# A change to a kernel

A Trainium2 kernel in raw Bass. Each change is traced through the code before it is run; then its result is given, and at the end why.

## The inputs

The reference program's inputs, by name, type and shape:

~~~text
L0_attn_x: float32 [8, 256, 128]
L0_attn_Wq: float32 [128, 128]
L0_attn_bq: float32 [128]
L0_attn_Wk: float32 [128, 128]
L0_attn_bk: float32 [128]
L0_attn_Wv: float32 [128, 128]
L0_attn_bv: float32 [128]
L0_attn_Wo: float32 [128, 128]
L0_attn_bo: float32 [128]
L0_ffn_gate_w: float32 [16, 128]
L0_ffn_w1: float32 [16, 128, 512]
L0_ffn_w2: float32 [16, 512, 128]
L1_attn_Wq: float32 [128, 128]
L1_attn_bq: float32 [128]
L1_attn_Wk: float32 [128, 128]
L1_attn_bk: float32 [128]
L1_attn_Wv: float32 [128, 128]
L1_attn_bv: float32 [128]
L1_attn_Wo: float32 [128, 128]
L1_attn_bo: float32 [128]
L1_ffn_W1: float32 [128, 512]
L1_ffn_b1: float32 [512]
L1_ffn_W2: float32 [512, 128]
L1_ffn_b2: float32 [128]
~~~

## The kernel

This version passes the check below. Parts that the changes do not touch are left out, as marked.

~~~python
from contextlib import ExitStack
import concourse.bass as bass
from concourse import mybir
F32 = mybir.dt.float32
BF16 = mybir.dt.bfloat16
U32 = mybir.dt.uint32
ALU = mybir.AluOpType
ACT = mybir.ActivationFunctionType
AX_X = mybir.AxisListType.X
P = 128
BATCH, SEQ, DM = 8, 256, 128
HEADS = 16
HD = DM // HEADS
HV = HD + 1
TILES = BATCH * SEQ // P
TOKENS = TILES * P
CH = 4
CHUNKS = TILES // CH
CT = CH * P
KT = SEQ // P
GROUPS = 4
JH = HEADS // GROUPS
ITERS = BATCH * GROUPS
VW = JH * HV
TOPU = 27
ROUNDS = 4
MASKED = 1024.0
SCALE = HD ** -0.5
EPS = 1e-5
NEG = -3.0e38
EXPERTS, HID = 16, 512
HC = HID // P
CAP = 160
CAPH = CAP // 2
SLOTS = EXPERTS * CAP
RING = 8
XB = 4
ER = TILES * EXPERTS
PARTS = 3
STACK = PARTS * PARTS * HD
def build(nc, x, w0, bqk0, bv0, bo0, gate, w1, w2, w5, bqk1, bv1, bo1, ffw1, ffb1, ffw2, ffb2,
          ident_d, neg_ident_d, hmask_d, cos_d, sin_d, triu_d, rev_d, spill_d, out):
    with ExitStack() as ctx:
        def sb(name, shape, dt=F32):
            return ctx.enter_context(nc.sbuf_tensor(name, shape, dt))
        def sem(name):
            return ctx.enter_context(nc.semaphore(name))
        def pair(name):
            return [sem(f"{name}0"), sem(f"{name}1")]
        dispatched = nc.dram_tensor("dispatched", (SLOTS + TOKENS, DM), F32, kind="Internal").ap()
        parts_d = nc.dram_tensor("parts_d", (BATCH, 2, PARTS, HD, HEADS * SEQ), BF16, kind="Internal").ap()
        expert_out = nc.dram_tensor("expert_out", (SLOTS, DM), F32, kind="Internal").ap()
# ... lines 53 to 115 left out
        ps = ctx.enter_context(nc.psum_tensor("ps", [P, 8, 512], F32))
# ... lines 117 to 172 left out
        def ps_T(m):
            return ps[:, m % 2, :]
        ps_out, ps_down = ps[:, 2, :], ps[:, 3, :]
        def ps_logits(c):
            return ps[:, 4 + c % 2, 0:CH * EXPERTS]
        ps_scores0 = ps[:, 2:4, :].rearrange("p a (b n) -> p (a b) n", b=KT)
        def ps_scores(hp):
            return ps[:, 2 * hp:2 * hp + 2, :].rearrange("p a (b n) -> p (a b) n", b=KT)
        ps_o = ps[:, 6, 0:SEQ]
        ps_ctx = ps[:, 7, 0:SEQ]
        def staggered(a, b):
            order = [(a, 0), (a, 1)] + [e for c in range(2, CHUNKS) for e in ((a, c), (b, c - 2))]
            return order + [(b, CHUNKS - 2), (b, CHUNKS - 1)]
# ... lines 186 to 189 left out
        AT = {e: m for m, e in enumerate(IN0 + OUT0 + IN1 + OUT1)}
        NORMS = {"qkv0": 0, "gates": 1, "qkv1": 2, "mlp": 3}
        @block.sync
        def _(sp):
# ... lines 194 to 213 left out
            def load_rows(i, s):
                e0 = i * RING + s * XB
                sp.dma_start(xg[:, s], dispatched[bass.ds(e0 * CAP, XB * CAP), :].rearrange("(a p) d -> p a d", p=CAPH))\
                    .then_inc(xg_in[s], 16)
            def store_rows(i, r):
                e = i * RING + r
                sp.wait_ge(y_saved, i * RING + r + 1)
                sp.dma_start(expert_out[bass.ds(e * CAP, CAP), :].rearrange("(a p) d -> p a d", p=CAPH), y_sb[:, r])\
                    .then_inc(y_out, 16)
# ... lines 223 to 231 left out
            for c in range(CHUNKS):
                sp.wait_ge(part_made, PARTS * (c + 1))
                for b in (2 * c, 2 * c + 1):
                    for a in range(PARTS):
                        for i in range(2):
                            sp.dma_start(parts_d[b, i, a].rearrange("d (h t) -> h d t", h=HEADS),
                                         parts[c % 2][:, a, i, b % 2 * SEQ:(b % 2 + 1) * SEQ]).then_inc(parts_out, 16)
                    sp.wait_ge(parts_out, 16 * 2 * PARTS * (b + 1))
                    if b >= 2:
                        sp.wait_ge(scores_done[1], 2 * GROUPS * (b - 1))
                    if b:
                        sp.wait_ge(stack_in, 16 * 4 * b)
                    rows = b % 2 * 2 * HEADS
                    for a in range(PARTS):
                        sp.dma_start(stack[a * STACK // PARTS:(a + 1) * STACK // PARTS, rows:rows + HEADS, :],
                                     parts_d[b, 0, a].unsqueeze(0).to_broadcast([PARTS, HD, HEADS * SEQ])).then_inc(stack_in, 16)
                    sp.dma_start(stack[0:STACK, rows + HEADS:rows + 2 * HEADS, :],
                                 parts_d[b, 1].rearrange("a d n -> (a d) n").unsqueeze(0).to_broadcast([PARTS, PARTS * HD, HEADS * SEQ]))\
                        .then_inc(stack_in, 16)
            with sp.Fori(0, CHUNKS) as c:
                sp.wait_ge(added, c + 1)
                sp.dma_start(out.rearrange("b (t p) d -> p (b t) d", p=P)[:, bass.ds(c * CH, CH), :],
# ... lines 254 to 256 left out
        def _(pool):
# ... lines 258 to 260 left out
            def rstd(n, c):
                pool.wait_ge(ln_step, (CH + 1) * (n * CHUNKS + c + 1))
                if n == 0 and c == 0:
                    pool.wait_ge(setup_done, 1)
                cs = slice(c * CH, (c + 1) * CH)
                nc.gpsimd.tensor_tensor(ln_rstd[:, cs], ln_ve[:, cs], neg_half[:, cs], ALU.pow).then_inc(rstd_done, 1)
            def add_bias(n, c, bias):
                pool.wait_ge(normed, CH * (n * CHUNKS + c + 1))
                xs = x_sb[:, c * CH:(c + 1) * CH, :]
                nc.gpsimd.tensor_tensor(xs, xs, bias[:].unsqueeze(1).to_broadcast([P, CH, DM]), ALU.add).then_inc(bias_added, 1)
            def spread(dst, i, it, hp):
                b, g = it // GROUPS, it % GROUPS
                src = qk_all[:, i, bass.ds(b * SEQ, SEQ)].unsqueeze(1).to_broadcast([P, 2, SEQ])
                m = hmask[:, bass.ds(g * JH + 2 * hp, 2)].unsqueeze(2).to_broadcast([P, 2, SEQ])
                return nc.gpsimd.tensor_tensor(dst[:, 2 * hp:2 * hp + 2, :], src, m, ALU.mult)
            def stage_q(it, hp):
                if it is not first:
                    pool.wait_ge(scores_done[0], 2 * it + hp - 1)
                spread(q_st, 0, it, hp).then_inc(q_staged[0], 1)
            def stack_row(it):
                return it // GROUPS % 2 * (2 * HEADS) + it % GROUPS * JH
            def stage_stacked(it, hp):
                if hp == 0:
                    pool.wait_ge(stack_in, 16 * 4 * (it // GROUPS + 1))
                if it is not first:
                    pool.wait_ge(scores_done[1], 2 * it + hp - 1)
                nc.gpsimd.tensor_copy(q_parts[:, 2 * hp:2 * hp + 2, :], stack[:, bass.ds(stack_row(it) + 2 * hp, 2), :])\
                    .then_inc(q_staged[1], 1)
            def leave(c, a):
                pool.wait_ge(part_made, PARTS * c + a + 1)
                whole = qk_all[:, :, c * CT:(c + 1) * CT] if a == 0 else left
                nc.gpsimd.tensor_tensor(left, whole, parts[c % 2][:, a], ALU.subtract).then_inc(left_made, 1)
            def stage_k(it, hp):
                if it is not first:
                    pool.wait_ge(probs_T[0], 2 * (2 * it + hp - 1))
                spread(k_st, 1, it, hp).then_inc(k_staged, 1)
            def masks(it, hp):
                n = 2 * it + hp
                pool.wait_ge(peak_done, n + 1)
                if it is not first:
                    pool.wait_ge(probs_T[0], 2 * (n - 1))
                pool.wait_ge(tops_done, 4 * n + 4)
                pool.sem_inc(mask_go, 1)
                for u in range(4):
                    nc.gpsimd.tensor_scalar(mask[:, hp, u, :], s_sb[:, hp, u, :], top[:, hp, u, TOPU - 1:TOPU], peak[:, hp, u:u + 1],
                                            ALU.is_lt, ALU.add).then_inc(masked, 1)
            def stage_v(L, it):
                b, g = it // GROUPS, it % GROUPS
                if it is not first:
                    pool.wait_ge(pv_done[L], 2 * it)
                nc.gpsimd.tensor_copy(
                    v_st[:, :, :, 0:HV],
                    v_all[:, bass.ds(b * KT, KT), bass.ds(g, 1), :].rearrange("p t a (j d) -> p t (a j) d", d=HV),
                ).then_inc(v_staged[L], 1)
            first = 0
            def serve0():
                pool.wait_ge(q_saved[0], CHUNKS)
                pool.wait_ge(k_saved[0], CHUNKS)
                pool.wait_ge(v_saved[0], TILES)
                pool.wait_ge(setup_done, 3)
                def step(it, values, following):
                    for hp in range(2):
                        if following is not None:
                            stage_q(following, hp)
                        stage_k(it, hp)
                        if values is not None and hp == 0:
                            stage_v(0, values)
                        masks(it, hp)
                stage_q(first, 0)
                stage_q(first, 1)
                step(first, None, 1)
                step(1, first, 2)
                with pool.Fori(2, ITERS - 1) as it:
                    step(it, it - 1, it + 1)
                step(ITERS - 1, ITERS - 2, None)
                stage_v(0, ITERS - 1)
            def serve1():
                pool.wait_ge(q_saved[1], CHUNKS)
                pool.wait_ge(v_saved[1], TILES)
                def step(it, values):
                    stage_stacked(it, 0)
                    stage_stacked(it, 1)
                    if values is not None:
                        stage_v(1, values)
                step(first, None)
                step(1, first)
                done = 2
                for c in range(1, CHUNKS):
                    for a in range(PARTS):
                        step(done + a, done + a - 1)
                        if a < PARTS - 1:
                            leave(c, a)
                    end = ITERS if c == CHUNKS - 1 else c * ITERS // CHUNKS
                    with pool.Fori(done + PARTS, end) as it:
                        step(it, it - 1)
                    done = end
                stage_v(1, ITERS - 1)
            for c in range(CHUNKS):
                rstd(0, c)
            pool.wait_ge(consts_in, 16 * 7)
            for c in range(CHUNKS):
                add_bias(0, c, bo_b[0])
            serve0()
            for c in range(CHUNKS):
                rstd(1, c)
            pool.wait_ge(zeroed, 16)
            pool.wait_ge(slots_ready, 2)
            for t in range(TILES):
                pool.indirect_dma_start(dispatched[:, :], bass.IndirectOffsetOnAxis(slot_idx[:, t:t + 1], 0),
                                        xn_all[:, t, :], None).then_inc(scattered, 16)
            for r in range(RING):
                pool.wait_ge(ey_done, r + 1)
                pool.dma_start(w1_ring[:, r], w1[RING + r]).then_inc(w_again[r], 16)
                pool.dma_start(w2_ring[:, r], w2[RING + r].rearrange("(c p) d -> p c d", p=P)).then_inc(w_again[r], 16)
            pool.wait_ge(y_out, 16 * EXPERTS)
            pool.wait_ge(scattered, 16 * TILES)
            for t in range(TILES):
                pool.indirect_dma_start(xn_all[:, t, :], None, expert_out[:, :],
                                        bass.IndirectOffsetOnAxis(back_idx[:, t:t + 1], 0)).then_inc(gathered[t // CH], 16)
            for c in range(CHUNKS):
                rstd(2, c)
            pool.wait_ge(late_in, 16 * 6)
            for c in range(CHUNKS):
                add_bias(2, c, bo_b[1])
                if c == 1:
                    for a in range(PARTS - 1):
                        leave(0, a)
            serve1()
            pool.wait_ge(ff_in, 16 * 4)
            for c in range(CHUNKS):
                rstd(3, c)
                if c:
                    add_bias(3, c - 1, ffb2_b)
            add_bias(3, CHUNKS - 1, ffb2_b)
        @block.scalar
        def _(act):
            def save_rowsT(use, c):
                m = AT[use, c]
                act.wait_ge(rows_T, m + 1)
                nc.scalar.activation(rowsT[:, m % 2, :], ps_T(m), ACT.Copy).then_inc(rowsT_saved, 1)
            def save_q(c):
                act.wait_ge(proj_done[0], 3 * c + 1)
                nc.scalar.activation(qk_all[:, 0, c * CT:(c + 1) * CT], ps_q, ACT.Identity, bias=bqk[0][:, 0:1]).then_inc(q_saved[0], 1)
            def save_rope_q(c):
                if c:
                    act.wait_ge(q_saved[1], c)
                for i, p in enumerate((ps_q, ps_qr)):
                    act.wait_ge(proj_done[1], 5 * c + 1 + i)
                    nc.scalar.activation(rope_t[:, i, 0, :], p, ACT.Identity, bias=bqk[1][:, 2 * i:2 * i + 1]).then_inc(rope_q, 1)
            def part(c, a):
                if a == 0:
                    act.wait_ge(q_saved[1], c + 1)
                    act.wait_ge(k_saved[1], c + 1)
                    if c >= 2:
                        act.wait_ge(parts_out, 16 * 4 * PARTS * (c - 1))
                else:
                    act.wait_ge(left_made, (PARTS - 1) * c + a)
                whole = qk_all[:, :, c * CT:(c + 1) * CT] if a == 0 else left
                nc.scalar.activation(parts[c % 2][:, a], whole, ACT.Copy).then_inc(part_made, 1)
            def save_logits(c):
                act.wait_ge(logits_done, c + 1)
                nc.scalar.activation(logits[:, c * CH:(c + 1) * CH, :], ps_logits(c).rearrange("p (t e) -> p t e", e=EXPERTS),
                                     ACT.Copy).then_inc(logits_saved, 1)
            def save_hidden(c):
                for i in range(2):
                    act.wait_ge(h_done, HC * c + i + 1)
                    nc.scalar.activation(hT[:, c % 2, i, :], ps[:, 4 + i, :], ACT.Relu, bias=ffb1_sb[:, i:i + 1]).then_inc(h_saved_a, 1)
            after = {"qkv0": save_q, "gates": save_logits, "qkv1": save_rope_q, "mlp": save_hidden}
            def walk(entries):
                save_rowsT(*entries[0])
                for e, following in zip(entries, entries[1:] + [None]):
                    if following:
                        save_rowsT(*following)
                    if e[0] in after:
                        after[e[0]](e[1])
                    if e == ("qkv1", 1):
                        for a in range(PARTS):
                            part(0, a)
            def exps(L, it, hp):
                n = 2 * it + hp
                act.wait_ge(neg_done[L], n + 1)
                if it is not first:
                    act.wait_ge(probs_T[L], 2 * (2 * it + hp - 2) + 2)
                src = ps_scores(hp)
                for u in range(4):
                    nc.scalar.activation(e_sb[:, hp, u, :], src[:, u, :], ACT.Exp,
                                         bias=negm[:, hp, u:u + 1], scale=SCALE).then_inc(exp_done[L], 1)
            def save_scores(it, hp):
                act.wait_ge(scores_done[0], 2 * it + hp + 1)
                if it is not first:
                    act.wait_ge(masked, 4 * (2 * it + hp - 1))
                nc.scalar.activation(s_sb[:, hp], ps_scores0, ACT.Copy).then_inc(scores_saved, 1)
            def top_exps(it, hp):
                n = 2 * it + hp
                for jj in range(2):
                    act.wait_ge(probs_T[0], 2 * n + jj + 1)
                    if it is not first:
                        act.wait_ge(pv_done[0], n - 1)
                    nc.scalar.activation(pt_sb[:, hp, jj].rearrange("p a n -> p (a n)"), ps[:, 4 + jj, :], ACT.Exp, scale=SCALE)\
                        .then_inc(pt_done[0], 1)
            def attention0():
                for hp in range(2):
                    save_scores(first, hp)
                save_scores(1, 0)
                top_exps(first, 0)
                save_scores(1, 1)
                top_exps(first, 1)
                with act.Fori(2, ITERS) as it:
                    save_scores(it, 0)
                    top_exps(it - 1, 0)
                    save_ot(0, it - 2)
                    save_scores(it, 1)
                    top_exps(it - 1, 1)
                top_exps(ITERS - 1, 0)
                save_ot(0, ITERS - 2)
                top_exps(ITERS - 1, 1)
                save_ot(0, ITERS - 1)
            def save_pt(it, hp):
                n = 2 * it + hp
                act.wait_ge(probs_T[1], 2 * n + 1)
                if it is not first:
                    act.wait_ge(pv_done[1], n - 1)
                nc.scalar.activation(pt_sb[:, hp, 0].rearrange("p a n -> p (a n)"), ps[:, 4, :], ACT.Copy).then_inc(pt_done[1], 1)
            def save_ot(L, it):
                act.wait_ge(pv_done[L], 2 * it + 2)
                if it is not first:
                    act.wait_ge(ctx_T[L], it)
                nc.scalar.activation(ot_sb[:], ps_o, ACT.Copy).then_inc(ot_saved[L], 1)
            first = 0
            def attention1():
                def step(it, prev):
                    exps(1, it, 0)
                    if prev is not None:
                        save_pt(prev, 1)
                    exps(1, it, 1)
                    save_pt(it, 0)
                    if prev is not None:
                        save_ot(1, prev)
                step(first, None)
                step(1, first)
                done = 2
                for c in range(1, CHUNKS):
                    for a in range(PARTS):
                        step(done + a, done + a - 1)
                        part(c, a)
                    end = ITERS if c == CHUNKS - 1 else c * ITERS // CHUNKS
                    with act.Fori(done + PARTS, end) as it:
                        step(it, it - 1)
                    done = end
                save_pt(ITERS - 1, 1)
                save_ot(1, ITERS - 1)
            act.wait_ge(consts_in, 16 * 7)
            walk(IN0)
            attention0()
            walk(OUT0)
            act.wait_ge(rstep, 2)
            nc.scalar.activation(rt[:, 1], rt[:, 0], ACT.Exp).then_inc(gate_exp, 1)
            def save_y(e):
                act.wait_ge(ey_done, e + 1)
                if e >= RING:
                    act.wait_ge(y_out, 16 * (e - RING + 1))
                nc.scalar.activation(y_sb[:, e % RING].rearrange("p a d -> p (a d)"),
                                     ps[0:CAPH, 6 + e % 2, 0:2 * DM], ACT.Copy).then_inc(y_saved, 1)
            for e in range(EXPERTS):
                act.wait_ge(xe_T, e + 1)
                if e >= 2:
                    act.wait_ge(eh_done, 2 * (e - 2) + 2)
                nc.scalar.activation(xeT[:, e % 2, :], ps[:, e % 2, 0:CAP], ACT.Copy).then_inc(xeT_done, 1)
                if e >= 2:
                    save_y(e - 2)
            save_y(EXPERTS - 2)
            save_y(EXPERTS - 1)
            act.wait_ge(late_in, 16 * 6)
            walk(IN1)
            attention1()
            act.wait_ge(ff_in, 16 * 4)
            walk(OUT1)
        @block.tensor
        def _(pe):
            first = 0
            def turn_rows(use, c):
                m = AT[use, c]
                if use in NORMS:
                    pe.wait_ge(normed, CH * (NORMS[use] * CHUNKS + c + 1))
                if m >= 2:
                    pe.wait_ge(rowsT_saved, m - 1)
                for t in range(CH):
                    mm = nc.tensor.transpose(ps_T(m)[:, t * P:(t + 1) * P], xn_all[:, c * CH + t, :], ident[:])
                mm.then_inc(rows_T, 1)
            def qkv(L, c, rT, tile):
                w = wqkvo[L]
                if c:
                    pe.wait_ge(q_saved[L], c)
                    pe.wait_ge(k_saved[L], c)
                    pe.wait_ge(v_saved[L], CH * c)
                nc.tensor.matmul(ps_q, w[:, 0, :], rT, start=True, stop=True).then_inc(proj_done[L], 1)
                if L == 1:
                    nc.tensor.matmul(ps_qr, w[:, 4, :], rT, start=True, stop=True).then_inc(proj_done[L], 1)
                nc.tensor.matmul(ps_k, w[:, 1, :], rT, start=True, stop=True).then_inc(proj_done[L], 1)
                if L == 1:
                    nc.tensor.matmul(ps_kr, w[:, 5, :], rT, start=True, stop=True).then_inc(proj_done[L], 1)
                for t in range(CH):
                    mm = nc.tensor.matmul(ps_v[:, t * P:(t + 1) * P], tile(t), w[:, 2, :], start=True, stop=True)
                mm.then_inc(proj_done[L], 1)
            def project(L, c, tile):
                if c:
                    pe.wait_ge(res_done[L], c)
                for t in range(CH):
                    mm = nc.tensor.matmul(ps_out[:, t * P:(t + 1) * P], tile(t), wqkvo[L][:, 3, :], start=True, stop=True)
                mm.then_inc(out_done[L], 1)
            def gates(c, tile):
                if c >= 2:
                    pe.wait_ge(logits_saved, c - 1)
                for t in range(CH):
                    mm = nc.tensor.matmul(ps_logits(c)[:, t * EXPERTS:(t + 1) * EXPERTS], tile(t), gate_sb[:], start=True, stop=True)
                mm.then_inc(logits_done, 1)
            def mlp(c, rT):
                for i in range(HC):
                    if c:
                        pe.wait_ge(h_saved_a if i < 2 else h_saved_v, 2 * c)
                    nc.tensor.matmul(ps[:, 4 + i, :], ffw1_sb[:, i * P:(i + 1) * P], rT, start=True, stop=True).then_inc(h_done, 1)
                if c:
                    mlp_down(c - 1)
                if c == CHUNKS - 1:
                    mlp_down(c)
            def mlp_down(c):
                pe.wait_ge(h_saved_a, 2 * c + 2)
                pe.wait_ge(h_saved_v, 2 * c + 2)
                if c:
                    pe.wait_ge(added, c)
                for t in range(CH):
                    for i in range(HC):
                        mm = nc.tensor.matmul(ps_down[:, t * P:(t + 1) * P], hT[:, c % 2, i, t * P:(t + 1) * P], ffw2_sb[:, i, :],
                                              start=(i == 0), stop=(i == HC - 1))
                mm.then_inc(ff_done, 1)
# ... lines 596 to 599 left out
                def tile(t):
                    return rT[:, t * P:(t + 1) * P]
# ... lines 602 to 609 left out
            def walk(entries):
                turn_rows(*entries[0])
                for e, following in zip(entries, entries[1:] + [None]):
                    if following:
                        turn_rows(*following)
                    product(*e)
            def scores(L, it, hp):
                pe.wait_ge(q_staged[L], 2 * it + hp + 1)
                if L == 0:
                    if not (it is first and hp == 0):
                        pe.wait_ge(scores_saved, 2 * it + hp)
                    dst = ps_scores0
                else:
                    if it is not first:
                        pe.wait_ge(exp_done[1], 4 * (2 * it + hp - 1))
                    dst = ps_scores(hp)
                b = it // GROUPS
                for jj in range(2):
                    if L == 0:
                        q, k = q_st, qk_all[:, 1, bass.ds(b * SEQ, SEQ)]
                    else:
                        q = q_parts
                        k = stack[:, bass.ds(b % 2 * (2 * HEADS) + HEADS + it % GROUPS * JH + 2 * hp + jj, 1), :].rearrange("p a n -> p (a n)")
                    for qt in range(KT):
                        mm = nc.tensor.matmul(dst[:, 2 * jj + qt, :], q[:, 2 * hp + jj, qt * P:(qt + 1) * P], k, start=True, stop=True)
                mm.then_inc(scores_done[L], 1)
            def masked_scores(it, hp):
# ... lines 637 to 639 left out
                for jj in range(2):
                    if not (it is first and hp == 0):
                        pe.wait_ge(pt_done[0], 2 * n + jj - 1)
                    pe.wait_ge(masked, 4 * n + 2 * jj + 2)
# ... lines 644 to 650 left out
                    mm.then_inc(probs_T[0], 1)
            def turn(L, it, hp):
                n = 2 * it + hp
                for jj in range(2):
                    pe.wait_ge(exp_done[L], 4 * n + 2 * jj + 2)
                    if not (it is first and hp == 0):
                        pe.wait_ge(pt_done_v if jj else pt_done[1], n)
                    for kt in range(KT):
                        for qt in range(KT):
                            mm = nc.tensor.transpose(ps[:, 4 + jj, kt * SEQ + qt * P:kt * SEQ + (qt + 1) * P],
                                                     e_sb[:, hp, 2 * jj + qt, kt * P:(kt + 1) * P], ident[:])
                    mm.then_inc(probs_T[L], 1)
            def sum_values(L, it, hp):
                n = 2 * it + hp
                if hp == 0:
                    pe.wait_ge(v_staged[L], it + 1)
                    if it is not first:
                        pe.wait_ge(ot_saved[L], it)
                if L == 0:
                    pe.wait_ge(pt_done[0], 2 * n + 2)
                else:
                    pe.wait_ge(pt_done[1], n + 1)
                    pe.wait_ge(pt_done_v, n + 1)
                for kt in range(KT):
                    for jj in range(2):
                        j = 2 * hp + jj
                        mm = nc.tensor.matmul(ps_o[32 * j:32 * j + 32, :], v_st[:, kt, j, :], pt_sb[:, hp, jj, kt, :],
                                              start=(kt == 0), stop=(kt == KT - 1), skip_group_check=True)
                mm.then_inc(pv_done[L], 1)
            def turn_back(L, it):
                pe.wait_ge(ot_saved[L], it + 1)
                if it is not first:
                    pe.wait_ge(ctx_done[L], it)
                for qt in range(KT):
                    mm = nc.tensor.transpose(ps_ctx[:, qt * P:(qt + 1) * P], ot_sb[:, qt * P:(qt + 1) * P], ident[:])
                mm.then_inc(ctx_T[L], 1)
            def attention0():
                scores(0, first, 0)
                scores(0, first, 1)
                scores(0, 1, 0)
                masked_scores(first, 0)
                scores(0, 1, 1)
                masked_scores(first, 1)
                sum_values(0, first, 0)
                with pe.Fori(2, ITERS) as it:
                    scores(0, it, 0)
                    masked_scores(it - 1, 0)
                    sum_values(0, it - 2, 1)
                    scores(0, it, 1)
                    masked_scores(it - 1, 1)
                    sum_values(0, it - 1, 0)
                    turn_back(0, it - 2)
                masked_scores(ITERS - 1, 0)
                sum_values(0, ITERS - 2, 1)
                masked_scores(ITERS - 1, 1)
                sum_values(0, ITERS - 1, 0)
                turn_back(0, ITERS - 2)
                sum_values(0, ITERS - 1, 1)
                turn_back(0, ITERS - 1)
            def attention1():
                L = 1
                scores(L, first, 0)
                scores(L, first, 1)
                turn(L, first, 0)
                scores(L, 1, 0)
                turn(L, first, 1)
                sum_values(L, first, 0)
                scores(L, 1, 1)
                turn(L, 1, 0)
                sum_values(L, first, 1)
                with pe.Fori(2, ITERS) as it:
                    scores(L, it, 0)
                    turn(L, it - 1, 1)
                    turn_back(L, it - 2)
                    sum_values(L, it - 1, 0)
                    scores(L, it, 1)
                    turn(L, it, 0)
                    sum_values(L, it - 1, 1)
                turn(L, ITERS - 1, 1)
                turn_back(L, ITERS - 2)
                sum_values(L, ITERS - 1, 0)
                sum_values(L, ITERS - 1, 1)
                turn_back(L, ITERS - 1)
            pe.wait_ge(consts_in, 16 * 7)
            walk(IN0)
            pe.wait_ge(q_saved[0], CHUNKS)
            pe.wait_ge(k_saved[0], CHUNKS)
            pe.wait_ge(v_saved[0], TILES)
            attention0()
            pe.wait_ge(route_in, 16 * 4)
            pe.wait_ge(ctx_done[0], ITERS)
            walk(OUT0)
            pe.wait_ge(mask_done, 1)
            pe.wait_ge(setup_dve, 3)
            flat = mask_b[:].rearrange("p t e -> p (t e)")
            nc.tensor.matmul(ps[:, 6, 0:ER], triu_b[:], flat, start=True, stop=False, skip_group_check=True)
            for t in range(1, TILES):
                mm = nc.tensor.matmul(ps[:, 6, t * EXPERTS:ER], ones_b[:], flat[:, 0:ER - t * EXPERTS], start=False,
                                      stop=(t == TILES - 1), skip_group_check=True)
            mm.then_inc(cum_done, 1)
            def expert_rows(e):
                s = (e // XB) % 2
                pe.wait_ge(xg_in[s], 16 * (e // RING + 1))
                if e >= 2:
                    pe.wait_ge(xeT_done, e - 1)
                for a in range(2):
                    mm = nc.tensor.transpose(ps[:, e % 2, a * CAPH:(a + 1) * CAPH], xg[:, s, 2 * (e % XB) + a, :], ident[0:CAPH, 0:CAPH])
                mm.then_inc(xe_T, 1)
            def expert_up(e):
                r = e % RING
                pe.wait_ge(w_in[r] if e < RING else w_again[r], 32)
                pe.wait_ge(xeT_done, e + 1)
                if e >= 2:
                    pe.wait_ge(relu_done, 2 * (e - 2) + 2)
                for bank in range(2):
                    for i in range(2):
                        c = 2 * bank + i
                        mm = nc.tensor.matmul(ps[:, 2 + 2 * (e % 2) + bank, i * CAP:(i + 1) * CAP],
                                              w1_ring[:, r, c * P:(c + 1) * P], xeT[:, e % 2, :], start=True, stop=True)
                    mm.then_inc(eh_done, 1)
            def expert_down(e):
                pe.wait_ge(relu_done, 2 * e + 2)
                if e >= 2:
                    pe.wait_ge(y_saved, e - 1)
                for a in range(2):
                    for c in range(HC):
                        mm = nc.tensor.matmul(ps[0:CAPH, 6 + e % 2, a * DM:(a + 1) * DM], ehT[:, e % 2, c, a * CAPH:(a + 1) * CAPH],
                                              w2_ring[:, e % RING, c, :], start=(c == 0), stop=(c == HC - 1))
                mm.then_inc(ey_done, 1)
            pe.wait_ge(logits_saved, CHUNKS)
            pe.wait_ge(slots_ready, 2)
            expert_rows(0)
            for e in range(EXPERTS):
                if e + 1 < EXPERTS:
                    expert_rows(e + 1)
                expert_up(e)
                if e:
                    expert_down(e - 1)
            expert_down(EXPERTS - 1)
            pe.wait_ge(relu_done, 2 * EXPERTS)
            pe.wait_ge(y_saved, EXPERTS)
            pe.wait_ge(late_in, 16 * 6)
# ... lines 793 to 801 left out
        def _(dve):
            first = 0
            def row_stats(n, c):
                for t in range(c * CH, (c + 1) * CH):
                    last = nc.vector.bn_stats(stats[:, t, :], x_sb[:, t, :])
                last.then_inc(stats_done, 1)
                dve.wait_ge(stats_done, n * CHUNKS + c + 1)
                for t in range(c * CH, (c + 1) * CH):
                    nc.vector.bn_aggr(ln_mv[:, t, :], stats[:, t, :]).then_inc(ln_step, 1)
                dve.wait_ge(ln_step, (CH + 1) * (n * CHUNKS + c) + CH)
                cs = slice(c * CH, (c + 1) * CH)
                nc.vector.tensor_scalar(ln_ve[:, cs], ln_mv[:, cs, 1], EPS, None, ALU.add).then_inc(ln_step, 1)
            def normalize(n, c):
                dve.wait_ge(rstd_done, n * CHUNKS + c + 1)
                for t in range(c * CH, (c + 1) * CH):
                    nc.vector.tensor_scalar(xn_all[:, t, :], x_sb[:, t, :], ln_mv[:, t, 0:1], ln_rstd[:, t:t + 1],
                                            ALU.subtract, ALU.mult).then_inc(normed, 1)
            def save_v(L, c, count):
                dve.wait_ge(proj_done[L], count)
                for t in range(CH):
                    dst = v_all[:, c * CH + t].rearrange("p g (j d) -> p g j d", d=HV)[:, :, :, 0:HD]
                    nc.vector.tensor_tensor(dst, ps_v[:, t * P:(t + 1) * P].rearrange("p (g j d) -> p g j d", g=GROUPS, j=JH),
                                            bv_b[L][:].rearrange("p (g j d) -> p g j d", g=GROUPS, j=JH), ALU.add).then_inc(v_saved[L], 1)
            def save_kv0(c):
                dve.wait_ge(proj_done[0], 3 * c + 2)
                nc.vector.tensor_scalar(qk_all[:, 1, c * CT:(c + 1) * CT], ps_k, bqk[0][:, 1:2], None, ALU.add).then_inc(k_saved[0], 1)
                save_v(0, c, 3 * c + 3)
            def save_qkv1(c):
                for i, p in enumerate((ps_k, ps_kr)):
                    dve.wait_ge(proj_done[1], 5 * c + 3 + i)
                    nc.vector.tensor_scalar(rope_t[:, i, 1, :], p, bqk[1][:, 2 * i + 1:2 * i + 2], None, ALU.add).then_inc(rope_step, 1)
                save_v(1, c, 5 * c + 5)
                dve.wait_ge(rope_q, 2 * c + 2)
                dve.wait_ge(rope_step, 6 * c + 2)
                for i, f in enumerate((cos_t, sin_t)):
                    nc.vector.tensor_tensor(rope_t[:, i], rope_t[:, i], f[:].unsqueeze(1).to_broadcast([P, 2, CT]), ALU.mult).then_inc(rope_step, 2)
                dve.wait_ge(rope_step, 6 * c + 6)
                nc.vector.tensor_tensor(qk_all[:, 1, c * CT:(c + 1) * CT], rope_t[:, 0, 1, :], rope_t[:, 1, 1, :], ALU.add).then_inc(k_saved[1], 1)
                nc.vector.tensor_tensor(qk_all[:, 0, c * CT:(c + 1) * CT], rope_t[:, 0, 0, :], rope_t[:, 1, 0, :], ALU.add).then_inc(q_saved[1], 1)
            def top_half(it, hp):
                n = 2 * it + hp
                dve.wait_ge(scores_saved, n + 1)
                if it is not first:
                    dve.wait_ge(masked, 4 * (n - 1))
                dve.sem_inc(top_step, 1)
                k = 1
                for r in range(ROUNDS):
                    src = rest if r else s_sb[:, hp]
                    last = r == ROUNDS - 1
                    for u in range(4):
                        if r:
                            dve.wait_ge(top_step, k - 3 + u * last)
                        nc.vector.max(top[:, hp, u, 8 * r:8 * r + 8], src[:, u, :]).then_inc(tops_done if last else top_step, 1)
                        k += not last
                    if r == 0:
                        dve.wait_ge(top_step, k)
                        nc.vector.tensor_scalar(peak[:, hp], top[:, hp, :, 0], 1 / MASKED, None, ALU.mult).then_inc(peak_done, 1)
                    if not last:
                        for u in range(4):
                            dve.wait_ge(top_step, k - 3)
                            nc.vector.match_replace(rest[:, u, :], top[:, hp, u, 8 * r:8 * r + 8], src[:, u, :], NEG).then_inc(top_step, 1)
                            k += 1
                dve.wait_ge(top_step, k)
                dve.sem_clear(top_step)
            def max_half(it, hp):
                s = ps_scores(hp)
                dve.wait_ge(scores_done[1], 2 * it + hp + 1)
                nc.vector.tensor_reduce(row_max[:, :, hp], s, AX_X, ALU.max).then_inc(max_done, 1)
                dve.wait_ge(max_done, 2 * it + hp + 1)
                nc.vector.tensor_scalar(negm[:, hp, :], row_max[:, :, hp], -SCALE, None, ALU.mult).then_inc(neg_done[1], 1)
            def contexts(L, it):
                b, g = it // GROUPS, it % GROUPS
                dve.wait_ge(ctx_T[L], it + 1)
                v = ps_ctx.rearrange("p (q j d) -> p q j d", q=KT, j=JH)
                nc.vector.reciprocal(recip[:], v[:, :, :, HD]).then_inc(recip_done[L], 1)
                dve.wait_ge(recip_done[L], it + 1)
                dst = xn_all[:, bass.ds(b * KT, KT), bass.ds(g * JH * HD, JH * HD)].rearrange("p q (j d) -> p q j d", d=HD)
                nc.vector.tensor_tensor(dst, v[:, :, :, 0:HD], recip[:].unsqueeze(3).to_broadcast([P, KT, JH, HD]), ALU.mult)\
                    .then_inc(ctx_done[L], 1)
            def attention0():
                for it in range(3):
                    top_half(it, 0)
                    top_half(it, 1)
                with dve.Fori(3, ITERS) as it:
                    top_half(it, 0)
                    contexts(0, it - 3)
                    top_half(it, 1)
                for it in range(ITERS - 3, ITERS):
                    contexts(0, it)
            def save_pt(it, hp):
                n = 2 * it + hp
                dve.wait_ge(probs_T[1], 2 * n + 2)
                if it is not first:
                    dve.wait_ge(pv_done[1], n - 1)
                nc.vector.tensor_copy(pt_sb[:, hp, 1].rearrange("p a n -> p (a n)"), ps[:, 5, :]).then_inc(pt_done_v, 1)
            def attention1():
                max_half(first, 0)
                max_half(first, 1)
                save_pt(first, 0)
                max_half(1, 0)
                save_pt(first, 1)
                max_half(1, 1)
                save_pt(1, 0)
                with dve.Fori(2, ITERS) as it:
                    max_half(it, 0)
                    save_pt(it - 1, 1)
                    contexts(1, it - 2)
                    max_half(it, 1)
                    save_pt(it, 0)
                save_pt(ITERS - 1, 1)
                contexts(1, ITERS - 2)
                contexts(1, ITERS - 1)
            def add_attention(L, c):
                dve.wait_ge(bias_added, (L * CHUNKS) + c + 1)
                dve.wait_ge(out_done[L], c + 1)
                xs = x_sb[:, c * CH:(c + 1) * CH, :]
                nc.vector.tensor_tensor(xs, xs, ps_out.rearrange("p (t d) -> p t d", d=DM), ALU.add).then_inc(res_done[L], 1)
                dve.wait_ge(res_done[L], c + 1)
                row_stats(2 * L + 1, c)
            nc.vector.memset(ones_b[:], 1.0).then_inc(setup_dve, 1)
            nc.vector.memset(zero_rows[:], 0.0).then_inc(setup_dve, 1)
            for c in range(CHUNKS + 2):
                if c < CHUNKS:
                    dve.wait_ge(x_in[c], 16)
                    row_stats(0, c)
                if 1 <= c <= CHUNKS:
                    normalize(0, c - 1)
                if c == 1:
                    dve.wait_ge(consts_in, 16 * 7)
                if c >= 2:
                    save_kv0(c - 2)
            attention0()
            dve.wait_ge(route_in, 16 * 4)
            nc.vector.tensor_copy(triu_b[:], triu[:]).then_inc(setup_dve, 1)
            for c in range(CHUNKS):
                add_attention(0, c)
                if c:
                    normalize(1, c - 1)
            normalize(1, CHUNKS - 1)
            steps = [0]
            def step(ins):
                ins.then_inc(rstep, 1)
                steps[0] += 1
                dve.wait_ge(rstep, steps[0])
            def col(a):
                return a.unsqueeze(2).to_broadcast([P, TILES, EXPERTS])
            lmax, who, esum, prob, place, keep, slot, tmp, weight = (rs[:, i, :] for i in range(9))
            dve.wait_ge(logits_saved, CHUNKS)
            step(nc.vector.tensor_reduce(lmax, logits[:], AX_X, ALU.max))
            step(nc.vector.tensor_tensor(rt[:, 0], logits[:], col(lmax), ALU.subtract))
            step(nc.vector.tensor_scalar(rt[:, 2], rt[:, 0], 0.0, None, ALU.is_ge))
            step(nc.vector.tensor_tensor(rt[:, 2], rt[:, 2], rev[:], ALU.mult))
            step(nc.vector.tensor_reduce(who, rt[:, 2], AX_X, ALU.max))
            step(nc.vector.tensor_tensor(rt[:, 3], rt[:, 2], col(who), ALU.is_equal))
            nc.vector.tensor_copy(mask_b[:], rt[:, 3]).then_inc(mask_done, 1)
            dve.wait_ge(gate_exp, 1)
            step(nc.vector.tensor_reduce(esum, rt[:, 1], AX_X, ALU.add))
            step(nc.vector.reciprocal(prob, esum))
            dve.wait_ge(cum_done, 1)
            step(nc.vector.tensor_tensor(rt[:, 0], rt[:, 3], ps[:, 6, 0:ER].rearrange("p (t e) -> p t e", e=EXPERTS), ALU.mult))
            step(nc.vector.tensor_reduce(place, rt[:, 0], AX_X, ALU.add))
            step(nc.vector.tensor_scalar(keep, place, float(CAP), None, ALU.is_le))
            step(nc.vector.tensor_scalar(tmp, who, -float(CAP), float(EXPERTS * CAP - 1), ALU.mult, ALU.add))
            step(nc.vector.tensor_tensor(slot, tmp, place, ALU.add))
            step(nc.vector.tensor_tensor(tmp, slot, spill[:], ALU.subtract))
            step(nc.vector.tensor_tensor(tmp, tmp, keep, ALU.mult))
            nc.vector.tensor_tensor(slot_idx[:], tmp, spill[:], ALU.add).then_inc(slots_ready, 1)
            nc.vector.tensor_tensor(back_idx[:], slot, keep, ALU.mult).then_inc(slots_ready, 1)
            step(nc.vector.tensor_tensor(weight, prob, keep, ALU.mult))
            for e in range(EXPERTS):
                for bank in range(2):
# ... lines 973 to 975 left out
                    nc.vector.tensor_scalar(ehT[:, e % 2, 2 * bank:2 * bank + 2, :].rearrange("p c n -> p (c n)"),
                                            ps[:, 2 + 2 * (e % 2) + bank, 0:2 * CAP], 0.0, None, ALU.max).then_inc(relu_done, 1)
            dve.wait_ge(ey_done, EXPERTS)
            nc.vector.memset(ring[STACK // 32 * 32:P], 0.0).then_inc(stack_zeroed, 1)
            def add_moe(c):
                dve.wait_ge(gathered[c], 16 * CH)
                for t in range(c * CH, (c + 1) * CH):
                    nc.vector.scalar_tensor_tensor(out=x_sb[:, t, :], in0=xn_all[:, t, :], scalar=weight[:, t:t + 1], in1=x_sb[:, t, :],
                                                   op0=ALU.mult, op1=ALU.add).then_inc(moe_added, 1)
                dve.wait_ge(moe_added, CH * (c + 1))
                row_stats(2, c)
# ... lines 987 to 997 left out
            def save_hidden(c):
                for i in range(2, HC):
                    dve.wait_ge(h_done, HC * c + i + 1)
                    nc.vector.tensor_scalar(hT[:, c % 2, i, :], ps[:, 4 + i, :], ffb1_sb[:, i:i + 1], 0.0, ALU.add, ALU.max).then_inc(h_saved_v, 1)
            def add_mlp(c):
                dve.wait_ge(bias_added, 2 * CHUNKS + c + 1)
                dve.wait_ge(ff_done, c + 1)
                xs = x_sb[:, c * CH:(c + 1) * CH, :]
                nc.vector.tensor_tensor(xs, xs, ps_down.rearrange("p (t d) -> p t d", d=DM), ALU.add).then_inc(added, 1)
# ... lines 1007 to 1015 left out
def kernel(**inputs):
    import numpy as np
    import concourse.bacc as bacc
    from concourse.bass_utils import run_bass_kernel_spmd
    a = {k: np.asarray(v) for k, v in inputs.items()}
    f32 = np.float32
    swap = np.arange(DM) ^ 1
    def columns(*rows):
        return np.ascontiguousarray(np.stack(rows, axis=1))
    d = np.arange(DM) % HD
    inv_freq = (f32(1.0) / f32(10000.0) ** (np.arange(0, HD, 2, dtype=f32) / f32(HD))).astype(f32)
    angle = (inv_freq[d % (HD // 2)][:, None] * np.tile(np.arange(SEQ, dtype=f32), CT // SEQ)[None, :]).astype(f32)
    sign = np.where(d % 2 == 0, f32(-1), f32(1))[:, None]
    token = np.arange(TILES, dtype=f32)[None, :] * P + np.arange(P, dtype=f32)[:, None]
    arrays = {
        "x": a["L0_attn_x"],
# ... lines 1032 to 1047 left out
        "neg_ident_d": np.eye(P, dtype=f32) * f32(-MASKED),
        "hmask_d": (np.arange(DM)[:, None] // HD == np.arange(HEADS)[None, :]).astype(f32),
        "cos_d": np.cos(angle).astype(f32),
        "sin_d": (sign * np.sin(angle)).astype(f32),
# ... lines 1052 to 1057 left out
    args = {k: nc.dram_tensor(f"in_{k}", v.shape, F32, kind="ExternalInput").ap() for k, v in arrays.items()}
    out = nc.dram_tensor("out_0", (BATCH, SEQ, DM), F32, kind="ExternalOutput").ap()
# ... lines 1060 to 1063 left out
~~~

## The check

Each version is built for the chip and then run in the instruction-level simulator with its race detector on. The run must end, and the outputs must be finite and agree with the reference within bounds. A version can fail by a data race, a semaphore race, a deadlock, NaN or inf, wrong values, a read of memory that it has not written, or a refusal by the build. The simulator fills memory that was never written with NaN and refuses most reads of bytes that still belong to an earlier tile.

## Change 1, to the kernel above

~~~diff
--- before.py
+++ after.py
@@ -488,25 +488,26 @@
                 nc.scalar.activation(ot_sb[:], ps_o, ACT.Copy).then_inc(ot_saved[L], 1)
             first = 0
             def attention1():
-                def step(it, prev):
+                def step(it, prev, before_prev):
+                    if before_prev is not None:
+                        save_ot(1, before_prev)
                     exps(1, it, 0)
                     if prev is not None:
                         save_pt(prev, 1)
                     exps(1, it, 1)
                     save_pt(it, 0)
-                    if prev is not None:
-                        save_ot(1, prev)
-                step(first, None)
-                step(1, first)
+                step(first, None, None)
+                step(1, first, None)
                 done = 2
                 for c in range(1, CHUNKS):
                     for a in range(PARTS):
-                        step(done + a, done + a - 1)
+                        step(done + a, done + a - 1, done + a - 2)
                         part(c, a)
                     end = ITERS if c == CHUNKS - 1 else c * ITERS // CHUNKS
                     with act.Fori(done + PARTS, end) as it:
-                        step(it, it - 1)
+                        step(it, it - 1, it - 2)
                     done = end
+                save_ot(1, ITERS - 2)
                 save_pt(ITERS - 1, 1)
                 save_ot(1, ITERS - 1)
             act.wait_ge(consts_in, 16 * 7)
@@ -708,29 +709,34 @@
                 sum_values(0, ITERS - 1, 1)
                 turn_back(0, ITERS - 1)
             def attention1():
-                L = 1
-                scores(L, first, 0)
-                scores(L, first, 1)
-                turn(L, first, 0)
-                scores(L, 1, 0)
-                turn(L, first, 1)
-                sum_values(L, first, 0)
-                scores(L, 1, 1)
-                turn(L, 1, 0)
-                sum_values(L, first, 1)
-                with pe.Fori(2, ITERS) as it:
-                    scores(L, it, 0)
-                    turn(L, it - 1, 1)
-                    turn_back(L, it - 2)
-                    sum_values(L, it - 1, 0)
-                    scores(L, it, 1)
-                    turn(L, it, 0)
-                    sum_values(L, it - 1, 1)
-                turn(L, ITERS - 1, 1)
-                turn_back(L, ITERS - 2)
-                sum_values(L, ITERS - 1, 0)
-                sum_values(L, ITERS - 1, 1)
-                turn_back(L, ITERS - 1)
+                second, last = 1, ITERS - 1
+                def first_step(it):
+                    scores(1, it, 1)
+                    turn(1, it - 1, 1)
+                    if it is not second:
+                        turn_back(1, it - 2)
+                    sum_values(1, it - 1, 0)
+                def second_step(it):
+                    if it is not last:
+                        scores(1, it + 1, 0)
+                    if it is not first:
+                        sum_values(1, it - 1, 1)
+                    turn(1, it, 0)
+                scores(1, first, 0)
+                scores(1, first, 1)
+                second_step(first)
+                first_step(second)
+                second_step(second)
+                with pe.Fori(2, ITERS - 1) as it:
+                    first_step(it)
+                    second_step(it)
+                first_step(last)
+                second_step(last)
+                turn(1, ITERS - 1, 1)
+                turn_back(1, ITERS - 2)
+                sum_values(1, ITERS - 1, 0)
+                sum_values(1, ITERS - 1, 1)
+                turn_back(1, ITERS - 1)
             pe.wait_ge(consts_in, 16 * 7)
             walk(IN0)
             pe.wait_ge(q_saved[0], CHUNKS)
@@ -897,17 +903,17 @@
             def attention1():
                 max_half(first, 0)
                 max_half(first, 1)
+                max_half(1, 0)
                 save_pt(first, 0)
-                max_half(1, 0)
+                max_half(1, 1)
                 save_pt(first, 1)
-                max_half(1, 1)
-                save_pt(1, 0)
                 with dve.Fori(2, ITERS) as it:
                     max_half(it, 0)
+                    save_pt(it - 1, 0)
+                    max_half(it, 1)
                     save_pt(it - 1, 1)
                     contexts(1, it - 2)
-                    max_half(it, 1)
-                    save_pt(it, 0)
+                save_pt(ITERS - 1, 0)
                 save_pt(ITERS - 1, 1)
                 contexts(1, ITERS - 2)
                 contexts(1, ITERS - 1)
~~~

### Trace

1. The diff, in order.
   - ACT `attention1`: `step` takes `before_prev`. `save_ot(1, it - 2)` now opens the step instead of `save_ot(1, it - 1)` closing it, and one `save_ot` joins the tail. It touches `ot_sb`, bank 6, `pv_done[1]`, `ctx_T[1]`, `ot_saved[1]`.
   - PE `attention1`: rewritten as `first_step` and `second_step`. `scores(1, it + 1, 0)` now comes before `turn(1, it, 0)`, and `sum_values(1, it - 1, 1)` also comes before that turn. It touches banks 0 to 7, `q_staged[1]`, `exp_done[1]`, `scores_done[1]`, `probs_T[1]`, `pt_done[1]`, `pt_done_v`, `v_staged[1]`, `pv_done[1]`, `ot_saved[1]`, `ctx_T[1]`, `ctx_done[1]`.
   - DVE `attention1`: `save_pt` is shifted later relative to `max_half`. It touches banks 0 to 3 and 5, `neg_done[1]`, `pt_done_v`.
   - The Pool program `serve1` is not altered. ITERS = 8 * 4 = 32, CHUNKS = 16 / 4 = 4, PARTS = 3.

2. Engine orders for the first trips, writing (it, hp).
   - PE: scores(0,0), scores(0,1), scores(1,0), turn(0,0), scores(1,1), turn(0,1), sum(0,0), scores(2,0), sum(0,1), turn(1,0). Loop trip 2: scores(2,1), turn(1,1), back(0), sum(1,0), scores(3,0), sum(1,1), turn(2,0).
   - ACT: exps(0,0), exps(0,1), pt(0,0); exps(1,0), pt(0,1), exps(1,1), pt(1,0); then ot(0), exps(2,0), pt(1,1), exps(2,1), pt(2,0), `part(1, 0)`.
   - DVE: max(0,0), max(0,1), max(1,0), pt(0,0), max(1,1), pt(0,1); max(2,0), pt(1,0), max(2,1), pt(1,1), contexts(0).
   - Pool: stacked(0,0), (0,1), (1,0), (1,1), v(0); then stacked(2,0), (2,1), v(1), `leave(1, 0)`, stacked(3,0), (3,1), v(2).

3. Do the `is` tests pick the right branches? `first`, `second` and `last` are the integers 0, 1 and 31, and the prologue and epilogue calls pass those same names. `first_step(second)` skips `turn_back`, `second_step(first)` skips the sum, and `second_step(last)` skips scores. The loop covers 2 to 30, so every scores, turn and sum appears once up to `first_step(last)` and the tail. This is sound.

4. Are the score banks safe with scores running further ahead? scores at n = 2*it + hp waits `exp_done[1] >= 4 * (n - 1)`, which is completion of exps n - 2, the last reader of banks 2*hp and 2*hp+1. exps n - 2 in turn waited on `neg_done`, which follows the `tensor_reduce` of the same banks. Closed for both readers.

5. Are banks 4 and 5 safe with DVE's copy later? turn at n waits `pt_done[1] >= n` for bank 4 and `pt_done_v >= n` for bank 5, so the copies of turn n - 1 are done. For `pt_sb`, each `save_pt` waits `pv_done[1] >= n - 1`, the sum of n - 2. For `e_sb`, exps waits `probs_T[1] >= 2 * (n - 2) + 2`. All three hold whatever the new order.

6. Does `ot_sb` or bank 6 lose protection? sum(it,0) waits `ot_saved[1] >= it`, so bank 6 is not overwritten before it is copied. `save_ot(it)` waits `ctx_T[1] >= it`, so `ot_sb` is not overwritten before the transposes read it. In trip 2, back(0) needs `ot_saved >= 1`. ACT's ot(0) needs `pv_done >= 2`, and sum(0,0) and sum(0,1) are already ahead on PE. No cycle there.

7. Next the start of the wait chain. scores(1,0) needs `exp_done >= 4` and `q_staged >= 3`. Both come, from exps(0,0) and stacked(1,0). turn(0,0) feeds pt(0,0) on ACT and DVE, so turn(0,1) gets its counts of 1. sum(0,0) gets v(0). scores(2,0) needs `exp_done >= 12`, which is exps(1,0), and `q_staged >= 5`, which is stacked(2,0). sum(0,1) and turn(1,0) then pass with both pt counts at 2.

8. Loop trip 2 on PE. scores(2,1), n = 5, needs `exp_done >= 16`, from exps(1,1), and `q_staged >= 6`, from stacked(2,1). turn(1,1), n = 3, needs pt counts of 3, from ACT pt(1,0) and DVE pt(1,0); both wait for turn(1,0), which is done. back(0) passes. sum(1,0) needs `v_staged >= 2`; Pool's `stage_v(1, 1)` waits `pv_done >= 2` and stands before `leave(1, 0)`. So PE reaches scores(3,0).

9. scores(3,0): n = 6, so `pe.wait_ge(q_staged[L], 2 * it + hp + 1)` asks for 7. Does Pool supply the seventh? Stackings for iterations 0, 1 and 2 give six. The seventh is stacked(3,0), in `step(done + a, ...)` with done = 2, a = 1. Between it and the sixth stands `leave(1, 0)`.

10. `leave(1, 0)` runs `pool.wait_ge(part_made, PARTS * c + a + 1)` = 3 + 0 + 1 = 4. `walk` on ACT issues `part(0, a)` three times after `("qkv1", 1)`, giving 3. The fourth is `part(1, 0)`, issued after `step(2, 1, 0)` on ACT. No other line of the ACT block increments `part_made`.

11. That ACT step ends with `save_pt(it, 0)` at it = 2: `act.wait_ge(probs_T[1], 2 * n + 1)` with n = 4, so 9. Each turn adds 2; turns (0,0), (0,1), (1,0), (1,1) give 8. The ninth is turn(2,0), jj = 0, which PE's second_step(2) issues after scores(3,0).

12. Could ACT or PE slip past? Each block's wait sits in program order ahead of the later instructions of its own engine, and the architecture page of the Trainium skill says each engine has its own instruction stream, with engines synchronizing only through semaphores. So PE holds at `q_staged >= 7`, Pool at `part_made >= 4`, ACT at `probs_T >= 9`. The three form a closed ring. In the old order turn(2,0) stood in trip 2 before scores(3,0) in trip 3, so the ninth count came without the seventh stacking.

13. Does anything earlier fail first? The DVE chain up to here: max(2,0) and max(2,1) need `scores_done` 5 and 6, both reached, and contexts(0) has `ctx_T` 1. The left-out lines of `product` and `masked_scores` belong to other phases and do not release this ring. The later chunks have the same pattern but are never reached.

14. Weighing: the buffer reuse in steps 4 to 6 is ordered by printed waits. The ring of steps 9 to 11 depends on fixed counts, not on timing, so it should stop every schedule at iteration 2 of the second attention. The forecast is a deadlock among PE, Pool and ACT.

Verdict before the run: it deadlocks (chance of passing: 3 in 100).

### Result

The version deadlocked.

~~~text
DeadlockException: Deadlock detected!
simulate(): machine quiescent with 8 timeline(s) still parked — deadlock:
  Core 0: PL waits for ACT, ACT waits for PE, PE waits for PL.
  The program has branches, so an instruction said to be still to come may never run.
  Core 0: PL is stuck at I-657 (TensorTensor, kernel.py:292): part_made (Sem208) is 3 and must be >= 4. ACT I-1250 (Activation, kernel.py:419) would add 1, but comes 3 instructions after I-1246, where ACT is stuck; 8 more instructions would add to it.
  Core 0: ACT is stuck at I-1246 (EventSemaphore, just before kernel.py:483): probs_T1 (Sem146) is 8 and must be >= 9. PE I-2650 (Matmult, kernel.py:661) adds 1 on each pass of its loop, and PE is stuck in that loop at I-4296; 9 more instructions would add to it.
  Core 0: PE is stuck at I-4296 (FusedRegOps, just before kernel.py:635): q_staged1 (Sem128) is 6 and must be >= 7. PL I-660 (TensorCopy, kernel.py:287) would add 1, but comes 2 instructions after I-657, where PL is stuck; 21 more instructions would add to it.
  Core 0: SP is stuck at I-158 (DMACopy, kernel.py:237): part_made (Sem208) is 3 and must be >= 6. ACT I-1250 (Activation, kernel.py:419) would add 1, but comes 3 instructions after I-1246, where ACT is stuck; 8 more instructions would add to it.
  Core 0: DVE is stuck at I-4026 (TensorReduce, kernel.py:875): scores_done1 (Sem132) is 6 and must be >= 7. PE I-2634 (Matmult, kernel.py:635) adds 1 on each pass of its loop, and PE is stuck in that loop at I-4
~~~

## Trying a fix

Steps 9 to 11 found this ring: PE needs `q_staged1` 7, PL needs `part_made` 4, and ACT stands at `probs_T1` 9 before the `part(1, 0)` that supplies that 4. Issuing each `part` before its ACT step supplies it early and keeps the new score order.

~~~diff
--- before.py
+++ after.py
@@ -502,6 +502,6 @@
                 for c in range(1, CHUNKS):
                     for a in range(PARTS):
+                        part(c, a)
                         step(done + a, done + a - 1, done + a - 2)
-                        part(c, a)
                     end = ITERS if c == CHUNKS - 1 else c * ITERS // CHUNKS
                     with act.Fori(done + PARTS, end) as it:
~~~

`part(1, 0)` now follows ACT's step 1, so `leave(1, 0)` releases stacked(3,0) before turn(2,0) is needed. Later, `part(c, a)` needs only `leave(c, a - 1)`, which the preceding ACT step already required through the next stacking. The same swap covers chunks 2 and 3. The `parts_out` waits ask for chunk c - 2, whose stores come early enough, and all counts stay unchanged. The remaining risk is a second fault in the reordered tail, though its waits recount without a ring. Chance of passing: 92 in 100.

The patched version passed the check.

The pass confirms that all 32 iterations finish with `part` ahead of its step; the patched version was not run on a chip. It cures the fault and keeps the reordering. It gives up running a step's `save_ot` and `exps` before that `part`. The forecast's "needs only `leave(c, a - 1)`" fails at a = 0, where `part` waits for `q_saved[1]`, `k_saved[1]` and, from c = 2, `parts_out`. By the printed waits, moving Pool's `leave` behind the next step's stackings would open the ring too.

## Why change 1 failed

The rule is in the code: a wait holds everything later on its engine, and waits that form a ring release nobody. In the first kernel the same `leave` was harmless because `turn(L, it, 0)` ran before the next iteration's scores. A chip would hang too: the hang page of the Trainium skill lists an unsatisfiable set of semaphore waits as a cause. The failing version was not run on a chip.

The trace in hindsight. Steps 8 to 12 decided it and hold. Step 1's list for DVE is incomplete: the diff also moves `contexts(1, it - 2)`, which reads bank 7, behind `max_half(it, 1)` and the second `save_pt`. `turn_back` waits for `ctx_done[1]`, so bank 7 stays ordered and the verdict does not turn on it. The patched version keeps the early `scores`, the later `save_pt` on DVE and the moved `save_ot`, so its pass supports the buffer orders that steps 4 to 6 closed. Step 13's claim that later chunks have the same pattern agrees with the code (at c = 2 `leave` needs 7 and 6 have been made), but no run shows it. Step 13 also touches left-out lines of `product` and `masked_scores`, and the verdict does not rest on them.

To carry over. When one engine is made to run a stage further ahead, recount for each engine that feeds it what stands in its queue before the newly needed increment, including side work such as `leave` that waits on a later stage of the same pipeline.
